# A change to a kernel

A Trainium2 kernel in raw Bass. Each change is traced through the code before it is run; then its result is given, and at the end why.

## The inputs

From the reference program:

~~~python
kernel_name = 'mk_flamingo_gated_d4_seqx_r4_61c94e'
~~~

The reference program's inputs, by name, type and shape:

~~~text
x: float32 [2, 1024, 256]
ctx_1024: float32 [2, 154, 256]
mask_BxS2_bk0: bool [2, 154]
g_xattn: float32 [4]
g_ffn: float32 [4]
L0_xattn_w_q: float32 [256, 256]
L0_xattn_w_k: float32 [256, 256]
L0_xattn_w_v: float32 [256, 256]
L0_ffn_Wr: float32 [256, 8]
L0_ffn_W1: float32 [8, 256, 1024]
L0_ffn_b1: float32 [8, 1024]
L0_ffn_W2: float32 [8, 1024, 256]
L0_ffn_b2: float32 [8, 256]
L1_xattn_ln_x_g: float32 [256]
L1_xattn_ln_x_b: float32 [256]
L1_xattn_ln_l_g: float32 [256]
L1_xattn_ln_l_b: float32 [256]
L1_xattn_q_gamma: float32 [64]
L1_xattn_k_gamma: float32 [64]
L1_xattn_W_q: float32 [256, 256]
L1_xattn_W_kv: float32 [256, 512]
L1_xattn_W_out: float32 [256, 256]
L1_xattn_b_out: float32 [256]
L1_ffn_W1: float32 [8, 256, 512]
L1_ffn_b1: float32 [8, 512]
L1_ffn_W3: float32 [8, 256, 512]
L1_ffn_b3: float32 [8, 512]
L1_ffn_W2: float32 [8, 512, 256]
L1_ffn_b2: float32 [8, 256]
L1_ffn_Wg: float32 [256, 8]
L1_ffn_bg: float32 [8]
L1_ffn_Wf: float32 [256, 256]
L1_ffn_bf: float32 [256]
L2_xattn_w_sim: float32 [768]
L2_xattn_b_sim: float32 [1]
L2_xattn_W_qv: float32 [1024, 256]
L2_xattn_b_qv: float32 [256]
L2_ffn_gate_w: float32 [8, 256]
L2_ffn_gate_b: float32 [8]
L2_ffn_rms_w: float32 [8]
L2_ffn_w1: float32 [8, 256, 512]
L2_ffn_b1: float32 [8, 512]
L2_ffn_w2: float32 [8, 512, 256]
L2_ffn_b2: float32 [8, 256]
L3_xattn_ln_g: float32 [256]
L3_xattn_ln_b: float32 [256]
L3_xattn_Wq: float32 [256, 1024]
L3_xattn_Wkv: float32 [256, 2048]
L3_xattn_Wm: float32 [256, 1024]
L3_xattn_Wo: float32 [1024, 256]
L3_xattn_bo: float32 [256]
L3_ffn_wg: float32 [32, 256]
L3_ffn_w1: float32 [32, 256, 256]
L3_ffn_w2: float32 [32, 256, 256]
L3_ffn_w3: float32 [32, 256, 256]
L3_ffn_sw1: float32 [256, 256]
L3_ffn_sw2: float32 [256, 256]
L3_ffn_sw3: float32 [256, 256]
~~~

## The kernel

This version passes the check below. Parts that the changes do not touch are left out, as marked.

~~~python
from contextlib import ExitStack, contextmanager
import concourse.bass as bass
from concourse import mybir
F32 = mybir.dt.float32
F32R = mybir.dt.float32r
I32 = mybir.dt.int32
U32 = mybir.dt.uint32
ALU = mybir.AluOpType
ACT = mybir.ActivationFunctionType
AX = mybir.AxisListType
P = 128
BATCH, SEQ, D = 2, 1024, 256
# ... lines 13 to 22 left out
    def __init__(self, engine, sem, first=0):
        self.engine, self.sem, self.first, self.n = engine, sem, first, 0
# ... lines 25 to 47 left out
def row_statistics(dve, chip, sem, first, source, twice=False):
# ... lines 49 to 55 left out
def aggregate(dve, sem, first, stats, mean, inv_std, small, twice=False):
# ... lines 57 to 96 left out
    def sb(name, shape, dtype=F32):
        return stack.enter_context(nc.sbuf_tensor(f"{stage}_{name}", shape, dtype))
# ... lines 99 to 101 left out
    def sem(name):
        semaphores.append(nc.alloc_semaphore(name=f"{stage}_{name}"))
        return semaphores[-1]
# ... lines 105 to 113 left out
        sb, _, _ = scope(nc, stack, "chip", clear=False)
# ... lines 115 to 125 left out
        self.before = sb("before", [P, P])
# ... lines 127 to 131 left out
def setup(nc, chip, I):
    with ExitStack() as stack:
        sb, psum, sem = scope(nc, stack, "setup")
# ... lines 135 to 139 left out
        def _(sp):
# ... lines 141 to 144 left out
            sp.dma_start(chip.gates[:, 0:4], I["g_xattn"].partition_broadcast(P)).then_inc(loaded, 16)
            sp.dma_start(chip.gates[:, 4:8], I["g_ffn"].partition_broadcast(P)).then_inc(loaded, 16)
# ... lines 147 to 177 left out
def l0_attention(nc, chip, I):
    with ExitStack() as stack:
        sb, psum, sem = scope(nc, stack, "l0a")
# ... lines 181 to 282 left out
        def _(dve):
# ... lines 284 to 295 left out
            def run(i, more):
# ... lines 297 to 305 left out
                for u in range(BATCH):
                    t = i + u * BATCH_TILES
                    step = Steps(dve, dve_steps, i * 6 + 3 * u)
                    step(dve.reciprocal(factor[:, u:u + 1], total[:, u:u + 1]))
# ... lines 310 to 315 left out
def spread(ap, n):
    return ap.unsqueeze(2).to_broadcast([ap.shape[0], ap.shape[1], n])
# ... lines 318 to 374 left out
def show_slots(dve, step, sem, place, slot, lane, column, lanes, columns, ids, at_column, of_token, at_lane):
# ... lines 376 to 379 left out
    step(dve.tensor_tensor(at_column, spread(column, width), columns.unsqueeze(1).to_broadcast([P, entries, width]), ALU.is_equal))
    step(dve.tensor_tensor(of_token, at_column, spread(ids, width), ALU.mult))
    for n in range(0, entries, TABLE_CHUNK):
        dve.tensor_tensor(at_lane[:, n:n + TABLE_CHUNK, :], spread(lane[:, n:n + TABLE_CHUNK], P),
                          lanes.unsqueeze(1).to_broadcast([P, TABLE_CHUNK, P]), ALU.is_equal).then_inc(sem, 1)
# ... lines 385 to 391 left out
def token_table(dve, step, sums, own, spare, table):
    step(dve.scalar_tensor_tensor(spare, sums, 0.0, own.to_broadcast([P, sums.shape[1]]), ALU.is_equal, ALU.mult))
# ... lines 394 to 419 left out
def mean_offsets(dve, step, chip, offset, p_sums):
    experts = offset.shape[2]
    step(dve.tensor_tensor(offset, spread(chip.mean[:], experts), p_sums.unsqueeze(1).to_broadcast([P, TILES, experts]), ALU.mult))
def l0_ffn(nc, chip, I):
# ... lines 424 to 431 left out
    with ExitStack() as stack:
        sb, psum, sem = scope(nc, stack, "l0f")
# ... lines 434 to 458 left out
        (loaded, b_loaded, b2_loaded, zeroed, rows_kept, constants, norm_steps, b1_turned, b1_kept, routed, exped, chose, ranked, route_steps,
         lanes_shown, inverted, tabled, placed, x_loaded, x_turned, x_kept, h_done, h_kept, y_done, y_kept, y_stored, added, y_free, passed) = (sem(n) for n in (
            "loaded", "b_loaded", "b2_loaded", "zeroed", "rows_kept", "constants", "norm_steps", "b1_turned", "b1_kept", "routed", "exped", "chose", "ranked",
            "route_steps", "lanes_shown", "inverted", "tabled", "placed", "x_loaded", "x_turned", "x_kept", "h_done", "h_kept", "y_done", "y_kept",
            "y_stored", "added", "y_free", "passed"))
# ... lines 464 to 471 left out
        def _(sp):
# ... lines 473 to 482 left out
            sp.dma_start(b2[:], I["L0_ffn_b2"].partition_broadcast(P)).then_inc(b2_loaded, 16)
# ... lines 484 to 530 left out
        def _(pe):
# ... lines 532 to 538 left out
            invert_slots(pe, p_route[:, 384:384 + SLOT_TILES], at_lane[:], of_token[:], lanes_shown).then_inc(inverted, 1)
# ... lines 540 to 549 left out
            with pe.Fori(0, E // 2) as i:
                for u in range(2):
                    pe.wait_ge(w_loaded[u], i * 32 + 32)
                    pe.sem_inc(passed, 1)
# ... lines 554 to 592 left out
        def _(dve):
# ... lines 594 to 608 left out
            step(dve.reciprocal(weight[:], weight[:]))
# ... lines 610 to 621 left out
            dve.wait_ge(inverted, 1)
# ... lines 623 to 643 left out
def l1_ffn(nc, chip, I):
# ... lines 645 to 651 left out
    with ExitStack() as stack:
        sb, psum, sem = scope(nc, stack, "l1f")
# ... lines 654 to 684 left out
        (loaded, b_loaded, b2_loaded, zeroed, rows_kept, constants, norm_steps, b_turned, b_kept, routed, exped, chose,
         ranked, route_steps, lanes_shown, inverted, placed, x_loaded, x_turned, x_kept, h_done, h3_kept, h13_kept,
         h_kept, y_done, y_kept, y_stored, all_stored, y_free, passed, mix_steps, mixed_turned, mixed_kept, out_done,
         added, biased) = (sem(n) for n in (
            "loaded", "b_loaded", "b2_loaded", "zeroed", "rows_kept", "constants", "norm_steps", "b_turned", "b_kept",
            "routed", "exped", "chose", "ranked", "route_steps", "lanes_shown", "inverted", "placed", "x_loaded",
            "x_turned", "x_kept", "h_done", "h3_kept", "h13_kept", "h_kept", "y_done", "y_kept", "y_stored",
            "all_stored", "y_free", "passed", "mix_steps", "mixed_turned", "mixed_kept", "out_done", "added", "biased"))
# ... lines 693 to 705 left out
        def _(sp):
            sp.dma_start(wg[:], I["L1_ffn_Wg"].rearrange("(c p) e -> p c e", p=P)).then_inc(loaded, 16)
            sp.dma_start(bg[:], I["L1_ffn_bg"].partition_broadcast(P)).then_inc(loaded, 16)
            for n, b in enumerate(("L1_ffn_b1", "L1_ffn_b3")):
                sp.dma_start(b13_rows[n * E * FC:(n + 1) * E * FC, :], I[b].rearrange("e (c p) -> (e c) p", p=P)).then_inc(b_loaded, 16)
            sp.dma_start(gbf[:], I["L1_ffn_bf"].partition_broadcast(P)).then_inc(b2_loaded, 16)
            sp.dma_start(b2[:], I["L1_ffn_b2"].partition_broadcast(P)).then_inc(b2_loaded, 16)
# ... lines 713 to 770 left out
        def _(pe):
# ... lines 772 to 778 left out
            invert_slots(pe, p_route[:, 384:384 + SLOT_TILES], at_lane[:], of_token[:], lanes_shown).then_inc(inverted, 1)
# ... lines 780 to 789 left out
            with pe.Fori(0, E // 2) as i:
                for u in range(2):
                    pe.wait_ge(w_loaded[u], i * 48 + 48)
                    pe.sem_inc(passed, 1)
# ... lines 794 to 861 left out
        def _(dve):
# ... lines 863 to 870 left out
            step(dve.tensor_tensor(logits[:], logits[:], bg[:].unsqueeze(1).to_broadcast([P, TILES, E]), ALU.add))
# ... lines 872 to 881 left out
            step(dve.reciprocal(total[:], total[:]))
            step(dve.tensor_tensor(weight[:], weight[:], total[:].unsqueeze(1).to_broadcast([P, K, TILES]), ALU.mult))
# ... lines 884 to 894 left out
            dve.wait_ge(inverted, 1)
            step(dve.tensor_copy(signed[:], p_route[:, 384:384 + SLOT_TILES]))
            step(dve.scalar_tensor_tensor(padding[:], signed[:], 0.0, own[:].to_broadcast([P, SLOT_TILES]), ALU.is_equal, ALU.mult))
# ... lines 898 to 913 left out
            for t in range(0, TILES, 4):
                dve.tensor_tensor(chip.x[:, t:t + 4, :], chip.x[:, t:t + 4, :], gbf[:].unsqueeze(1).to_broadcast([P, 4, D]), ALU.add
# ... lines 916 to 952 left out
def l2_attention(nc, chip, I):
    with ExitStack() as stack:
        sb, psum, sem = scope(nc, stack, "l2a")
# ... lines 956 to 983 left out
        def _(sp):
            sp.dma_start(wsim_rows[:], I["L2_xattn_w_sim"].rearrange("(c p) -> c p", p=P)).then_inc(loaded, 16)
            sp.dma_start(b_sim[:], I["L2_xattn_b_sim"].rearrange("(a d) -> a d", a=1)).then_inc(loaded, 16)
            sp.dma_start(b_qv[:], I["L2_xattn_b_qv"].partition_broadcast(P)).then_inc(loaded, 16)
# ... lines 988 to 1121 left out
        def _(pool):
            pool.wait_ge(gb_made, 1)
            for i in range(STEPS):
                pool.wait_ge(staged, 2 * i + 2)
                pool.tensor_tensor(pair(chip.x, i), pair(chip.x, i), b_qv[:].unsqueeze(1).to_broadcast([P, BATCH, D]), ALU.add
# ... lines 1127 to 1134 left out
        def _(dve):
# ... lines 1136 to 1146 left out
            def scale(i):
                dve.wait_ge(exped, 2 * i + 2)
                step = Steps(dve, scaled, 2 * i)
                step(dve.reciprocal(factor[:, i % 2, :], total[:, i % 2, :]))
# ... lines 1151 to 1200 left out
            step(dve.reciprocal(inv_sums[:], pa[:, 1, 0:BATCH]))
# ... lines 1202 to 1209 left out
def l2_ffn(nc, chip, I):
    E, F = 8, 512
    FC = F // P
    BLOCK = 512
    BLOCKS = TOKENS // BLOCK
    with ExitStack() as stack:
        sb, psum, sem = scope(nc, stack, "l2f")
# ... lines 1217 to 1224 left out
        hidden = sb("hidden", [P, FC, BLOCK])
        hidden_hi, hidden_lo = sb("hidden_hi", [P, 2, FC, BLOCK], F32R), sb("hidden_lo", [P, 2, FC, BLOCK], F32R)
# ... lines 1227 to 1232 left out
        w_hi_made, w_lo_made, x_hi_made, x_lo_made, lo_made, passed = (sem(n) for n in ("w_hi_made", "w_lo_made", "x_hi_made", "x_lo_made", "lo_made", "passed"))
# ... lines 1234 to 1245 left out
        def _(sp):
# ... lines 1247 to 1249 left out
            sp.dma_start(gate_b[:], I["L2_ffn_gate_b"].partition_broadcast(P)).then_inc(loaded, 16)
            sp.dma_start(rms_w[:], I["L2_ffn_rms_w"].partition_broadcast(P)).then_inc(loaded, 16)
# ... lines 1252 to 1258 left out
        def _(pool):
            with pool.Fori(0, E // 2) as i:
                for u in range(2):
                    pool.wait_ge(w_loaded[u], i * 32 + 32)
                    pool.wait_ge(y_done, i * (4 * BLOCKS) + (2 * (u + 1) * BLOCKS + 1))
                    pool.sem_inc(passed, 1)
                    pool.tensor_copy(w_hi[:, u, :, :], w[:, u, :, :]).then_inc(w_hi_made, 1)
        @block.tensor
        def _(pe):
# ... lines 1268 to 1281 left out
            def run(i, more):
                first = more
                def make_hidden(n):
# ... lines 1285 to 1290 left out
                    tokens = slice(b * BLOCK, (b + 1) * BLOCK)
# ... lines 1292 to 1320 left out
        def _(act):
            turn_act(act, chip, turn, p_h)
            act.wait_ge(gate_kept, 3)
            for b in range(BLOCKS):
                tokens = slice(b * BLOCK, (b + 1) * BLOCK)
# ... lines 1326 to 1344 left out
        def _(dve):
# ... lines 1346 to 1355 left out
            for b in range(BLOCKS):
                tokens = slice(b * BLOCK, (b + 1) * BLOCK)
# ... lines 1358 to 1362 left out
            step(dve.tensor_tensor(logits[:], p_s[:, 1, 0:TILES * E].rearrange("p (t e) -> p t e", e=E),
                                   gate_b[:].unsqueeze(1).to_broadcast([P, TILES, E]), ALU.add))
# ... lines 1365 to 1368 left out
            step(dve.tensor_tensor(logits[:], logits[:], rms_w[:].unsqueeze(1).to_broadcast([P, TILES, E]), ALU.mult))
# ... lines 1370 to 1373 left out
            step(dve.tensor_copy(y[:], b2_sum[:].unsqueeze(1).to_broadcast([P, TILES, D])))
# ... lines 1375 to 1400 left out
            step(dve.reciprocal(weight[:], weight[:]))
            step(dve.tensor_scalar(other[:], weight[:], 1e-6, None, ALU.add))
            step(dve.reciprocal(other[:], other[:]))
# ... lines 1404 to 1410 left out
HEAD = 64
KEYS = SEQ + CTX
KEY_CHUNKS = 10
BLOCK = 512
BLOCKS_PER_BATCH = SEQ // BLOCK
# ... lines 1416 to 1419 left out
FIRST_OUT, LAST_OUT = ("o0", "o1", "o2", "o3"), ("o4", "o5", "o6", "o7")
OWN_FIRST, OWN_LAST = ("e0", "e1", "e2", "e3"), ("e4", "e5", "e6", "e7")
def key_chunk(c):
    if c < BATCH_TILES:
        return c * P, P
    row, rows = CHUNKS[c - BATCH_TILES]
    return SEQ + row, rows
def part_columns(part):
    if part == "kc":
        return slice(SEQ, KEYS)
    return slice(int(part[1]) * BLOCK, (int(part[1]) + 1) * BLOCK)
def head_rows(h):
    return (slice(0, HEAD), slice(HEAD, P)) if h == 0 else (slice(HEAD, P), slice(0, HEAD))
def extra_rows(h):
    return slice(HEAD, HEAD + 8) if h == 0 else slice(0, 8)
def second_rows(h):
    return slice(0, HEAD + 8) if h == 0 else slice(0, P)
class Uses:
    def __init__(self, names, done, read, maxima):
        self.names, self.done, self.read, self.maxima = names, done, read, maxima
    def bank(self, name):
        return self.names.index(name) % 2
    def done_with(self, name):
        return self.done + (self.names.index(name) + 1)
    def read_before(self, name):
        return self.read + self.names.index(name) // 2
    def read_with(self, name):
        return self.read + (self.names.index(name) // 2 + 1)
class Attention:
    def __init__(self, sb, psum, sem, projected, gate, split=False, out_t=None):
        self.gate, self.split = gate, split
        self.lag = 4 if split else 2
        self.slots_together = 1 if split else 2
        self.pt_slots = 5 if split else 4
        self.exp_slots = 4
        self.prepares = 8 if split else 7
        self.q1 = sb("q1", [P, 2, 2, SEQ], F32R)
        self.q2 = sb("q2", [P, 2, 2, SEQ], F32R)
        self.k1 = sb("k1", [P, 2, 2, KEYS], F32R)
        self.k2 = sb("k2", [P, 2, 2, KEYS], F32R)
        self.v = sb("v", [P, 2, KEY_CHUNKS, 2, HEAD + 1], F32R if split else F32)
        self.pt = sb("pt", [P, 4, BLOCK])
        if split:
            self.v_lo = sb("v_lo", [P, 2, KEY_CHUNKS, 2, HEAD + 1], F32R)
            self.pt_hi, self.pt_lo = sb("pt_hi", [P, self.pt_slots, BLOCK], F32R), sb("pt_lo", [P, self.pt_slots, BLOCK], F32R)
            self.v_kept, self.lo_made = sem("v_kept"), sem("lo_made")
# ... lines 1466 to 1474 stand in the diff
        self.first_banks = (banks[:, 0:3, :], banks[:, 3:6, :])
        self.side = psum("side", [P, 2, 512])
        self.side_read = [sem("side_read0"), sem("side_read1")]
# ... lines 1478 to 1486 stand in the diff
            self.order = list(Q_PARTS + V_PARTS + FIRST_OUT + ("nA",) + LAST_OUT + ("nB",))
        else:
            self.order = list(FIRST_OUT + ("nA",) + LAST_OUT + ("nB",))
        self.prologue = Uses(self.first_order, 0, 0, 0)
    def uses_before(self, unit):
        first, each = len(self.first_order), len(self.order)
        return unit * each + first, unit * (each // 2) + first // 2
    def cycle(self, unit):
        done, read = self.uses_before(unit)
        return Uses(self.order, done, read, unit * 16 + 16)
    def last(self, unit):
        done, read = self.uses_before(unit)
        return Uses(list(FIRST_OUT + LAST_OUT + OWN_FIRST), done, read, 0)
    def epilogue(self, unit):
        done, read = self.uses_before(unit)
        return Uses(list(OWN_LAST), done + 12, read + 6, 0)
class Projection:
    def __init__(self, pe, act, dve, kept, keys_ready, w_out_ready, w_out):
        self.pe, self.act, self.dve, self.kept, self.keys_ready = pe, act, dve, kept, keys_ready
        self.w_out_ready, self.w_out = w_out_ready, w_out
class Mask:
    def __init__(self, row, ones, columns):
        self.row, self.ones, self.columns = row, ones, columns
def attention_prepare(pool, chip, a):
    ones = lambda ap: pool.memset(ap.bitcast(F32), 1.0).then_inc(a.prepared, 1)
    zeros = lambda ap: pool.memset(ap.bitcast(F32), 0.0).then_inc(a.prepared, 1)
    ones(a.k2[HEAD:HEAD + 8, :, 0, :])
    zeros(a.k2[0:HEAD, :, 1, :])
    zeros(a.q2[0:HEAD, :, 1, :])
    pool.wait_ge(a.prepared, 2)
    ones(a.k2[0:8, :, 1, :])
    ones(a.v[:, :, :, :, HEAD:HEAD + 1])
    if a.split:
        zeros(a.v_lo[:, :, :, :, HEAD:HEAD + 1])
    zeros(a.out_t[:, 1, :])
    pool.tensor_scalar(a.minus[:], chip.ident[0:8, 0:8], -1.0, None, ALU.mult).then_inc(a.prepared, 1)
def is_first(unit):
    return isinstance(unit, int) and unit == 0
def number(unit, g):
    return unit * GROUPS + (g + 1)
def side_pe(pe, chip, a, uses, name, unit, u, project):
    bank = a.side[:, uses.bank(name), :]
    if not (isinstance(unit, int) and uses is a.prologue and uses.read_before(name) == 0):
        pe.wait_ge(a.side_read[uses.bank(name)], uses.read_before(name))
    if name[0] == "n":
        h = "AB".index(name[1])
        pe.wait_ge(a.maxed, uses.maxima + 8 * (h + 1))
        ins = pe.transpose(bank[0:8, 0:P], a.maxima[:, h * 8:h * 8 + 8], chip.ident[:])
    elif name[0] == "o":
        t = int(name[1])
        if t == 0:
            pe.wait_ge(a.ot_done, number(unit, -3) + 3)
            project.w_out_ready(pe, unit, u)
        if t == 4:
            pe.wait_ge(a.ot_done, number(unit, -1) + 3)
        ins = pe.matmul(bank[:, 0:D], a.out_t[:, 1 - u, t * P:(t + 1) * P], project.w_out(unit), start=True, stop=True)
    elif name[0] == "e":
        t = int(name[1])
        if t % 4 == 0:
            pe.wait_ge(a.ot_done, number(unit, 1 if t == 0 else 3) + 3)
            project.w_out_ready(pe, unit + 1, 1 - u)
        ins = pe.matmul(bank[:, 0:D], a.out_t[:, u, t * P:(t + 1) * P], project.w_out(unit + 1), start=True, stop=True)
# ... lines 1549 to 1551 left out
def scores_pe(pe, a, unit, u, n, mask, uses, project):
# ... lines 1553 to 1562 left out
    for c in range(3):
        at, end = c * BLOCK, min((c + 1) * BLOCK, KEYS)
# ... lines 1565 to 1584 left out
def attention_pe(pe, chip, a, unit, u, uses, project, mask=None, following=True):
    slots = side_slots(bool(a.parts))
    pe.wait_ge(a.k_doubled, unit * 96 + 96)
    before = uses.read
# ... lines 1589 to 1592 left out
    def multiply_values(unit, u, n):
        b, h, c = n // 20, (n // 10) % 2, n % 10
        row, rows = key_chunk(c)
        if a.split:
# ... lines 1597 to 1599 left out
        if c == 0:
            pe.wait_ge(a.o_kept, number(unit, n // 10))
        slot = n % a.pt_slots
        parts = ((a.v, a.pt_hi), (a.v_lo, a.pt_hi), (a.v, a.pt_lo)) if a.split else ((a.v, a.pt),)
        for k, (v, pt) in enumerate(parts):
            ins = pe.matmul(a.o_bank[0:HEAD + 1, :], v[0:rows, u, c, h, :], pt[0:rows, slot, :],
                            start=c == 0 and k == 0, stop=c == KEY_CHUNKS - 1 and k == len(parts) - 1)
        ins.then_inc(a.pv_done, 1)
    def multiply_keys(n):
# ... lines 1609 to 1611 left out
        queries = slice(b * BLOCK, (b + 1) * BLOCK)
# ... lines 1613 to 1624 left out
    for at in range(0, SLOTS_OF_UNIT, a.slots_together):
# ... lines 1626 to 1630 left out
        for n in together:
            if n >= a.lag:
                multiply_values(unit, u, n - a.lag)
            elif not is_first(unit):
                multiply_values(unit - 1, 1 - u, SLOTS_OF_UNIT + n - a.lag)
    if not following:
        for n in range(SLOTS_OF_UNIT - a.lag, SLOTS_OF_UNIT):
            multiply_values(unit, u, n)
def attention_act(act, a, unit, u, uses, scale, project, mask=None, following=True):
    slots = side_slots(bool(a.parts))
    for n in range(SLOTS_OF_UNIT):
        b, h, c = n // 20, (n // 10) % 2, n % 10
        row, rows = key_chunk(c)
        act.wait_ge(a.pv_done, unit * SLOTS_OF_UNIT + (n + 1))
        act.wait_ge(a.st_done, unit * SLOTS_OF_UNIT + (n + 1))
        if n % 10 == a.lag and n > 10:
            keep_group(act, a, unit, n // 10 - 1)
        if n == a.lag and not is_first(unit):
            keep_group(act, a, unit - 1, GROUPS - 1)
        bias = mask.columns[0:rows, u * 2 + c - 8:u * 2 + c - 7] if mask is not None and c >= 8 else 0.0
        if a.split:
# ... lines 1652 to 1662 left out
def keep_group(act, a, unit, g):
    act.wait_ge(a.pv_done, unit * SLOTS_OF_UNIT + (10 * (g + 1) + a.pt_slots))
    act.wait_ge(a.ot_done, number(unit, g) + 1)
    act.copy(a.out[0:HEAD + 1, g % 2, :], a.o_bank[0:HEAD + 1, :]).then_inc(a.o_kept, 1)
def keep_part_act(act, a, uses, name, unit, u):
# ... lines 1668 to 1671 left out
    if name[0] == "v":
        j = int(name[1])
        for c in (2 * j, 2 * j + 1):
            _, rows = key_chunk(c)
            ins = act.copy(a.v[0:rows, u, c, :, 0:HEAD],
                           bank[0:rows, (c % 2) * P:(c % 2 + 1) * P].rearrange("p (h d) -> p h d", h=2))
        ins.then_inc(a.v_kept if a.split else a.side_read[uses.bank(name)], 1)
        return
    to, columns = (a.q1 if name[0] == "q" else a.k1), part_columns(name)
    for h in range(2):
        hi, _ = head_rows(h)
        act.copy(to[hi, u, h, columns], bank[hi, 0:columns.stop - columns.start]).then_inc(a.hi_kept, 1)
def keep_part_dve(dve, a, uses, name, unit, u):
    bank = a.side[:, uses.bank(name), :]
    if name[0] == "n":
        h = "AB".index(name[1])
        dve.wait_ge(a.side_done, uses.done_with(name))
        dve.tensor_tensor(a.q2[extra_rows(h), u, h, :].rearrange("p (t q) -> p t q", q=P),
                          bank[0:8, 0:P].unsqueeze(1).to_broadcast([8, 8, P]), spread(a.minus[:], P), ALU.mult
                          ).then_inc(a.side_read[uses.bank(name)], 1)
        return
    if name[0] == "v" and a.split:
        j = int(name[1])
        dve.wait_ge(a.v_kept, unit * 5 + (j + 1))
        for c in (2 * j, 2 * j + 1):
            _, rows = key_chunk(c)
            ins = dve.tensor_tensor(a.v_lo[0:rows, u, c, :, 0:HEAD],
                                    bank[0:rows, (c % 2) * P:(c % 2 + 1) * P].rearrange("p (h d) -> p h d", h=2),
                                    a.v[0:rows, u, c, :, 0:HEAD].bitcast(F32), ALU.subtract)
        ins.then_inc(a.side_read[uses.bank(name)], 1)
    if name not in Q_PARTS:
        return
    columns = part_columns(name)
    dve.wait_ge(a.hi_kept, unit * 10 + 2 * (Q_PARTS.index(name) + 1))
    for h in range(2):
        hi, other = head_rows(h)
        source = a.q1 if name[0] == "q" else a.k1
        out = a.q2[hi, u, h, columns] if name[0] == "q" else a.k1[other, u, h, columns]
        ins = dve.tensor_tensor(out, bank[hi, 0:columns.stop - columns.start], source[hi, u, h, columns].bitcast(F32), ALU.subtract)
    ins.then_inc(a.side_read[uses.bank(name)], 1)
def add_output(dve, chip, a, uses, name, u):
    t = int(name[1]) + u * BATCH_TILES
    dve.wait_ge(a.side_done, uses.done_with(name))
    dve.scalar_tensor_tensor(chip.x[:, t, :], a.side[:, uses.bank(name), 0:D], a.gate, chip.x[:, t, :],
                             ALU.mult, ALU.add).then_inc(a.side_read[uses.bank(name)], 1)
def largest(dve, a, unit, n):
    banks = a.s_bank if unit is not None else a.first_banks[n % 2]
    dve.wait_ge(a.scored, (n + 1) if unit is None else unit * 16 + (n + 1))
    dve.tensor_reduce(a.maxima[:, n:n + 1], banks.rearrange("p a b -> p (a b)")[:, 0:KEYS], AX.X, ALU.max).then_inc(a.maxed, 1)
# ... lines 1721 to 1729 stand in the diff
                if name[0] in "oe":
                    add_output(dve, chip, a, uses, name, 1 - u if name[0] == "o" else u)
                else:
                    keep_part_dve(dve, a, uses, name, unit + 1, 1 - u)
        if following:
            if project.dve is not None:
                project.dve(dve, unit + 1, 1 - u, n)
            for m in range(16):
                if score_slot(m) == n:
                    largest(dve, a, unit + 1, m)
        if a.split:
            slot, rows = n % a.pt_slots, key_chunk(n % 10)[1]
# ... lines 1742 to 1767 stand in the diff
    for g in range(GROUPS - 1):
        scale_group(pool, a, number(unit, g), g, u)
# ... lines 1770 to 1783 stand in the diff
        act.mul(a.out[0:HEAD, 1, n * P:(n + 1) * P], chip.ones[0:HEAD, :], 0.0)
        ins = act.copy(a.out[HEAD:HEAD + 1, 1, n * P:(n + 1) * P], chip.ones[HEAD:HEAD + 1, :])
    ins.then_inc(a.o_kept, 1)
# ... lines 1787 to 1793 stand in the diff
        scale_group(pool, a, k, 3, 1)
def double_parts(sp, a, unit, u):
    for j, name in enumerate(Q_PARTS):
        sp.wait_ge(a.hi_kept, unit * 10 + 2 * (j + 1))
        columns = part_columns(name)
        for h in range(2):
            hi, other = head_rows(h)
            if name[0] == "q":
                sp.dma_start(a.q1[other, u, h, columns].bitcast(F32), a.q1[hi, u, h, columns].bitcast(F32)).then_inc(a.q_doubled, 16)
            else:
                sp.dma_start(a.k2[hi, u, h, columns].bitcast(F32), a.k1[hi, u, h, columns].bitcast(F32)).then_inc(a.k_doubled, 16)
def first_maxima_pe(pe, chip, a, project, mask=None):
    for name in a.parts:
        side_pe(pe, chip, a, a.prologue, name, 0, 0, project)
    for h in range(2):
        for m in range(8):
            scores_pe(pe, a, None, 0, 8 * h + m, mask, a.prologue, project)
        side_pe(pe, chip, a, a.prologue, "n" + "AB"[h], 0, 0, project)
    pe.wait_ge(a.prepared, a.prepares)
def first_maxima_dve(dve, a):
    for h in range(2):
        for m in range(8):
            largest(dve, a, None, 8 * h + m)
        dve.wait_ge(a.prepared, a.prepares)
        keep_part_dve(dve, a, a.prologue, "n" + "AB"[h], 0, 0)
def attention_units(engine, pairs, cycle):
    units = BATCH * pairs
    cycle(0, 0, True)
    if pairs > 2:
        with engine.Fori(0, pairs - 2) as i:
            cycle(i * BATCH + 1, 1, True)
            cycle(i * BATCH + 2, 0, True)
    cycle(units - 3, 1, True)
    cycle(units - 2, 0, True)
    cycle(units - 1, 1, False)
BIAS_STEPS = TILES // 2
def add_bias_pool(pool, chip, turn, gb_made, gb):
    pool.wait_ge(gb_made, 1)
    pool.wait_ge(turn.staged, TILES)
    for t in range(0, TILES, 2):
        pool.tensor_tensor(chip.x[:, t:t + 2, :], chip.x[:, t:t + 2, :], gb.unsqueeze(1).to_broadcast([P, 2, D]), ALU.add
                           ).then_inc(gb_made, 1)
def l1_attention(nc, chip, I):
    PAIRS = 2
    INNER = 2 * HEAD * PAIRS
    HEADS = 2 * PAIRS
    CT = 2 * BATCH
    SCALE = HEAD ** -0.5
    OFF = 1e30
    with ExitStack() as kept_stack:
        sb, _, sem = scope(nc, kept_stack, "l1a")
# ... lines 1845 to 1852 left out
        with ExitStack() as stack:
# ... lines 1854 to 1878 left out
            def _(sp):
                for k, name in enumerate(("ln_x_g", "ln_x_b", "ln_l_g", "ln_l_b")):
                    sp.dma_start(rows_in[2 * k:2 * k + 2, :], I["L1_xattn_" + name].rearrange("(c p) -> c p", p=P)).then_inc(loaded, 16)
                for k, name in enumerate(("q_gamma", "k_gamma")):
                    for h in range(2):
                        sp.dma_start(rows_in[8 + k:9 + k, h * HEAD:(h + 1) * HEAD],
                                     I["L1_xattn_" + name].rearrange("(a d) -> a d", a=1)).then_inc(loaded, 16)
                sp.dma_start(mask_bytes[:], I["mask_BxS2_bk0"].rearrange("b c -> (b c)").rearrange("(a d) -> a d", a=1)).then_inc(loaded, 16)
                sp.dma_start(gb[:], I["L1_xattn_b_out"].partition_broadcast(P)).then_inc(loaded, 16)
# ... lines 1888 to 2002 left out
            def _(dve):
# ... lines 2004 to 2021 left out
                def add_squares(n):
# ... lines 2023 to 2025 left out
                    dve.tensor_reduce(sums[0:rows, n, first // HEAD:2 * HEADS],
                                      squares[0:rows, n % 2, first:2 * INNER].rearrange("p (h d) -> p h d", d=HEAD), AX.X, ALU.add
                                      ).then_inc(reduced, 1)
                def find_roots(half_of):
# ... lines 2030 to 2032 left out
                    step(dve.tensor_scalar(part(sums), part(sums), HEAD * 1e-16, None, ALU.max))
                    inverse_root(dve, step, part(inv), part(sums), 1.0 / HEAD, 0.0, (part(value), part(half)))
                def scale_tile(n):
# ... lines 2036 to 2038 left out
                    part = qk[0:rows, t, first:2 * INNER].rearrange("p (h d) -> p h d", d=HEAD)
                    dve.tensor_tensor(part, part, spread(inv[0:rows, n, first // HEAD:2 * HEADS], HEAD), ALU.mult).then_inc(scaled, 1)
# ... lines 2041 to 2049 left out
        with ExitStack() as stack:
            sb, psum, sem = scope(nc, stack, "l1a2")
            a = Attention(sb, psum, sem, projected=False, gate=chip.gates[:, 1:2],
                                  out_t=chip.xn[:, 0:8, :].rearrange("p (u t) d -> p u (t d)", u=2))
# ... lines 2054 to 2061 left out
            def keep_hi_act(act, unit, u, n):
                if 2 <= n < 7:
                    name = Q_PARTS[n - 2]
                    to = a.q1 if name[0] == "q" else a.k1
                    for h in range(2):
                        hi, _ = head_rows(h)
                        act.copy(to[hi, u, h, part_columns(name)], source_of(name, unit // 2, u)[hi]).then_inc(a.hi_kept, 1)
                if n == 7:
                    for h in range(2):
                        at = unit // 2 * P + h * HEAD
                        act.copy(a.v[:, u, 0:8, h, 0:HEAD], v_all[:, u * 8:u * 8 + 8, at:at + HEAD])
                        for c in range(2):
                            rows = CHUNKS[c][1]
                            act.copy(a.v[0:rows, u, 8 + c, h, 0:HEAD], v_all[0:rows, TILES + 2 * u + c, at:at + HEAD])
            def keep_lo_dve(dve, unit, u, n):
                if not 2 <= n < 7:
                    return
                name = Q_PARTS[n - 2]
                dve.wait_ge(a.hi_kept, unit * 10 + 2 * (n - 1))
                for h in range(2):
                    hi, other = head_rows(h)
                    columns = part_columns(name)
                    hi_values = (a.q1 if name[0] == "q" else a.k1)[hi, u, h, columns].bitcast(F32)
                    out = a.q2[hi, u, h, columns] if name[0] == "q" else a.k1[other, u, h, columns]
                    ins = dve.tensor_tensor(out, source_of(name, unit // 2, u)[hi], hi_values, ALU.subtract)
                ins.then_inc(lo_kept, 1)
            project = Projection(
                pe=None, act=keep_hi_act, dve=keep_lo_dve, kept=None,
                keys_ready=lambda pe, unit, uses: pe.wait_ge(lo_kept, unit * 5 + 5),
                w_out_ready=lambda pe, unit, u: None,
                w_out=lambda unit: wo[:, max(unit - 1, 0) // 2, :])
            uses_of = lambda unit, following: (a.cycle if following else a.last)(unit)
            @block.tensor
            def _(pe):
                pe.sem_inc(a.pv_done, a.pt_slots)
                pe.wait_ge(wo_loaded, 16)
                first_maxima_pe(pe, chip, a, project, mask)
                attention_units(pe, PAIRS, lambda unit, u, following: attention_pe(
                    pe, chip, a, unit, u, uses_of(unit, following), project, mask, following))
                last = BATCH * PAIRS - 1
                for name in OWN_LAST:
                    side_pe(pe, chip, a, a.epilogue(last), name, last, 1, project)
            @block.scalar
            def _(act):
                attention_start_act(act, chip, a)
                for n in range(8):
                    keep_hi_act(act, 0, 0, n)
                attention_units(act, PAIRS, lambda unit, u, following: attention_act(
                    act, a, unit, u, uses_of(unit, following), SCALE, project, mask, following))
            @block.vector
            def _(dve):
                for n in range(8):
                    keep_lo_dve(dve, 0, 0, n)
                first_maxima_dve(dve, a)
                attention_units(dve, PAIRS, lambda unit, u, following: attention_dve(
                    dve, chip, a, unit, u, uses_of(unit, following), project, following))
                attention_end(None, dve, None, a, BATCH * PAIRS - 1)
                for name in OWN_LAST:
                    add_output(dve, chip, a, a.epilogue(BATCH * PAIRS - 1), name, 1)
            @block.gpsimd
# ... lines 2122 to 2128 stand in the diff
            @block.sync
            def _(sp):
                double_parts(sp, a, 0, 0)
                attention_units(sp, PAIRS, lambda unit, u, following: attention_sync(sp, a, unit, u, following))
                attention_end(sp, None, None, a, BATCH * PAIRS - 1)
def l3_attention(nc, chip, I):
    PAIRS = 8
    INNER = 2 * HEAD * PAIRS
    SCALE = HEAD ** -0.5
    with ExitStack() as stack:
        sb, psum, sem = scope(nc, stack, "l3a")
        w = sb("w", [P, 4, DC, P])
        wo = sb("wo", [P, D])
        ln_rows, ln = sb("ln_rows", [2 * DC, P]), sb("ln", [P, 2 * DC])
        gb = sb("gb", [P, D])
        a = Attention(sb, psum, sem, projected=True, gate=chip.gates[:, 3:4], split=True)
        turn = TurnSemaphores(sem, "t")
        loaded, norm_steps, gb_made, ln_turned, ln_kept, w_loaded, wo_loaded = (sem(n) for n in (
            "loaded", "norm_steps", "gb_made", "ln_turned", "ln_kept", "w_loaded", "wo_loaded"))
        block = stack.enter_context(nc.Block())
        def load_weights(sp, pair):
            for k, (name, at) in enumerate((("L3_xattn_Wq", 0), ("L3_xattn_Wkv", 0), ("L3_xattn_Wkv", INNER), ("L3_xattn_Wm", 0))):
                sp.dma_start(w[:, k, :, :], I[name].rearrange("(c p) n -> p c n", p=P)[:, :, bass.ds(pair * P + at, P)]).then_inc(w_loaded, 16)
        def load_w_out(sp, pair):
            sp.dma_start(wo[:], I["L3_xattn_Wo"][bass.ds(pair * P, P), :]).then_inc(wo_loaded, 16)
        def project_pe(pe, bank, name, unit, u):
            if name == "q0" and u == 0:
                first = isinstance(unit, int) and unit == 0
                pe.wait_ge(w_loaded, 64 if first else unit * 32 + 96)
            base = u * SEQ
            if name[0] == "v":
                for chunk in (2 * int(name[1]), 2 * int(name[1]) + 1):
                    at, rows = key_chunk(chunk)
                    out = bank[0:rows, (chunk % 2) * P:(chunk % 2 + 1) * P]
                    for c in range(DC):
                        tokens = chip.xt[:, c, base + at:base + at + rows] if at < SEQ else \
                            chip.ctxt[:, c, u * CTX + at - SEQ:u * CTX + at - SEQ + rows]
                        ins = pe.matmul(out, tokens, w[:, 2 if at < SEQ else 3, c, :], start=c == 0, stop=c == DC - 1)
                return ins
            k = {"q": 0, "k": 1}[name[0]]
            if name == "kc":
                out, source, at, k = bank[:, 0:CTX], chip.ctxt, u * CTX, 3
            else:
                out, source, at = bank[:, 0:BLOCK], chip.xt, base + int(name[1]) * BLOCK
            for c in range(DC):
                ins = pe.matmul(out, w[:, k, c, :], source[:, c, at:at + out.shape[1]], start=c == 0, stop=c == DC - 1)
            return ins
# ... lines 2176 to 2183 left out
        def _(sp):
            sp.dma_start(ln_rows[0:DC, :], I["L3_xattn_ln_g"].rearrange("(c p) -> c p", p=P)).then_inc(loaded, 16)
            sp.dma_start(ln_rows[DC:2 * DC, :], I["L3_xattn_ln_b"].rearrange("(c p) -> c p", p=P)).then_inc(loaded, 16)
            sp.dma_start(gb[:], I["L3_xattn_bo"].partition_broadcast(P)).then_inc(loaded, 16)
# ... lines 2188 to 2208 left out
            cycle(BATCH * PAIRS - 1, 1, False, None)
            attention_end(sp, None, None, a, BATCH * PAIRS - 1)
        @block.tensor
        def _(pe):
            pe.sem_inc(a.pv_done, a.pt_slots)
            pe.wait_ge(loaded, 48)
            pe.transpose(a.side[:, 0, 0:2 * DC], ln_rows[:], chip.ident[0:2 * DC, 0:2 * DC]).then_inc(ln_turned, 1)
            turn_pe(pe, chip, turn, a.banks)
            pe.wait_ge(turn.turned_read, TILES)
            pe.wait_ge(wo_loaded, 16)
            first_maxima_pe(pe, chip, a, project)
            attention_units(pe, PAIRS, lambda unit, u, following: attention_pe(
                pe, chip, a, unit, u, (a.cycle if following else a.last)(unit), project, following=following))
            last = BATCH * PAIRS - 1
            for name in OWN_LAST:
                side_pe(pe, chip, a, a.epilogue(last), name, last, 1, project)
        @block.scalar
        def _(act):
            attention_start_act(act, chip, a)
            act.wait_ge(ln_turned, 1)
            act.copy(ln[:], a.side[:, 0, 0:2 * DC]).then_inc(ln_kept, 1)
            act.wait_ge(ln_kept, 1)
            turn_act(act, chip, turn, a.banks, scale=ln[:, 0:DC], bias=ln[:, DC:2 * DC])
            for name in a.parts:
                keep_part_act(act, a, a.prologue, name, 0, 0)
            attention_units(act, PAIRS, lambda unit, u, following: attention_act(
                act, a, unit, u, (a.cycle if following else a.last)(unit), SCALE, project, following=following))
        @block.vector
        def _(dve):
            row_statistics(dve, chip, norm_steps, 0, chip.x, twice=True)
            normalize_dve(dve, chip, turn, chip.x)
            dve.wait_ge(loaded, 48)
            dve.tensor_scalar(gb[:], gb[:], a.gate, None, ALU.mult).then_inc(gb_made, 1)
            dve.sem_inc(a.lo_made, a.exp_slots)
            for name in a.parts:
                keep_part_dve(dve, a, a.prologue, name, 0, 0)
            first_maxima_dve(dve, a)
            dve.wait_ge(gb_made, 1 + BIAS_STEPS)
            attention_units(dve, PAIRS, lambda unit, u, following: attention_dve(
                dve, chip, a, unit, u, (a.cycle if following else a.last)(unit), project, following=following))
            attention_end(None, dve, None, a, BATCH * PAIRS - 1)
            for name in OWN_LAST:
                add_output(dve, chip, a, a.epilogue(BATCH * PAIRS - 1), name, 1)
        @block.gpsimd
        def _(pool):
            attention_prepare(pool, chip, a)
# ... lines 2255 to 2261 stand in the diff
def l3_ffn(nc, chip, I, out):
    E, F, K = 32, 256, 4
    G, KEPT_GROUPS = 8, 4
    FC = F // P
    CAP = TOKENS * K * 5 // (E * 4)
    PIECES = ((0, P), (P, P), (2 * P, CAP - 2 * P))
    PIECE_COLUMNS, WHOLE = len(PIECES), 2
    REST = PIECES[WHOLE][1]
    PAIRS, AT_ONCE = E // 2, 4
    TABLE = E * PIECE_COLUMNS
    ENTRIES = TILES * K
    COLUMN_CHUNK = 16
    FAR = 65536.0
    TAKEN, NEVER = -4.0, -9.0
    TOKEN_AT, WEIGHTS_AT, ROW = D, D + 4, D + 4 + E
    rows = nc.dram_tensor("l3f_rows", [TOKENS + PIECE_COLUMNS * P, ROW], F32, kind="Internal").ap()
    sums = nc.dram_tensor("l3f_sums", [TOKENS + PIECE_COLUMNS * P, D], F32, kind="Internal").ap()
    with ExitStack() as stack:
        sb, psum, sem = scope(nc, stack, "l3f")
        wg_rows, wg = sb("wg_rows", [E, D]), sb("wg", [P, DC, E])
        sw1, sw3, sw2 = sb("sw1", [P, DC, F]), sb("sw3", [P, DC, F]), sb("sw2", [P, FC, D])
        w1, w3, w2 = sb("w1", [P, 2, DC, F]), sb("w3", [P, 2, DC, F]), sb("w2", [P, 2, FC, D])
        empty = sb("empty", [P, PIECE_COLUMNS, ROW])
        x_ext = sb("x_ext", [P, TILES, ROW])
        probs = sb("probs", [P, TILES, E])
        scores, chosen = sb("scores", [P, TILES, E]), sb("chosen", [P, TILES, E])
        open_scores, left_scores = sb("open_scores", [P, TILES, E + K]), sb("left_scores", [P, TILES, E + K])
        groups, left_groups = sb("groups", [P, TILES, G + K]), sb("left_groups", [P, TILES, G + K])
        largest_groups, largest_scores, places = (sb(n, [P, TILES, 8]) for n in ("largest_groups", "largest_scores", "places"))
        closed = sb("closed", [P, TILES, G])
        restart, bases, rank, upto = (sb(n, [P, E, TILES]) for n in ("restart", "bases", "rank", "upto"))
        best, total = sb("best", [P, TILES]), sb("total", [P, TILES])
        slot, lane, column_of = (sb(n, [P, TILES, K], I32) for n in ("slot", "lane", "column_of"))
        lanes, columns, ids, own = sb("lanes", [P, P], I32), sb("columns", [P, TABLE], I32), sb("ids", [P, TILES]), sb("own", [P, TABLE])
        of_token = sb("of_token", [P, ENTRIES, TABLE], F32R)
        at_lane = sb("at_lane", [P, ENTRIES, P], F32R)
        spare, table = sb("spare", [P, TABLE]), sb("table", [P, TABLE + 2 * PIECE_COLUMNS], I32)
        in_index, rest_index = sb("in_index", [P, 2, WHOLE], I32), sb("rest_index", [P, PAIRS], I32)
        rest_weight, rest_tile = sb("rest_weight", [REST, 2, PAIRS]), sb("rest_tile", [P, D])
        token_index, row_weight = sb("token_index", [P, 2, PIECE_COLUMNS], I32), sb("row_weight", [P, 2, WHOLE])
        z_silu, z_hidden = (chip.xn[:, n:n + 4, :].rearrange("p (f a) d -> p f (a d)", f=FC) for n in (0, 4))
        x_rows, xt = sb("x_rows", [P, 2, WHOLE, ROW]), sb("xt", [P, 2, DC, CAP])
        silu, hidden, y_rows = sb("silu", [P, FC, CAP]), sb("hidden", [P, FC, CAP]), sb("y_rows", [P, 2, 3, D])
        rest_flat = at_lane[:].bitcast(F32).rearrange("p n l -> p (n l)")[:, 0:PAIRS * ROW]
        rest_rows = rest_flat.rearrange("p (i r) -> p i r", r=ROW)
        p_xt, p_h, p_y = psum("p_xt", [P, DC, 512]), psum("p_h", [P, 4, 512]), psum("p_y", [P, 2, 512])
        turn = TurnSemaphores(sem, "t")
        (loaded, s_loaded, zeroed, constants, norm_steps, wg_turned, wg_kept, routed, exped, chose, ranked,
         route_steps, rows_kept, columns_shown, tokens_shown, lanes_shown, inverted, tabled, indexed, z_done,
         z_silu_kept, z_kept, z_out, z_added, x_turned, xt_kept, h_done, silu_kept, h_kept, y_done, y_kept, y_free,
         summed, based, copied, meta_kept, weighed, probs_kept, taken) = (sem(n) for n in (
            "loaded", "s_loaded", "zeroed", "constants", "norm_steps", "wg_turned", "wg_kept", "routed", "exped",
            "chose", "ranked", "route_steps", "rows_kept", "columns_shown", "tokens_shown", "lanes_shown", "inverted",
# ... lines 2315 to 2320 left out
        rest_indexed, rest_ready, rest_kept, passed = sem("rest_indexed"), sem("rest_ready"), sem("rest_kept"), sem("passed")
# ... lines 2322 to 2423 left out
        def _(pe):
# ... lines 2425 to 2477 left out
            ins.then_inc(inverted, 1)
# ... lines 2479 to 2481 left out
            def turn_rows(e, u, i):
                pe.wait_ge(x_loaded[u], i * (16 * WHOLE) + 16 * WHOLE)
                pe.wait_ge(rest_kept, i + 1)
                pe.sem_inc(passed, 1)
# ... lines 2486 to 2518 left out
        def _(act):
# ... lines 2520 to 2539 left out
            def run(e, u, i, more):
# ... lines 2541 to 2544 left out
                if more and u == 0:
                    act.wait_ge(x_turned, e + 2)
                    act.wait_ge(rest_ready, i + 2)
                    act.sem_inc(passed, 1)
# ... lines 2549 to 2558 left out
        def _(dve):
# ... lines 2560 to 2572 left out
            step(dve.reciprocal(total[:], total[:]))
# ... lines 2574 to 2599 left out
            step(dve.tensor_tensor(open_scores[:, :, 0:E].rearrange("p t (g n) -> p t g n", g=G), scores[:].rearrange("p t (g n) -> p t g n", g=G),
                                   closed[:].unsqueeze(3).to_broadcast([P, TILES, G, E // G]), ALU.subtract))
# ... lines 2602 to 2607 left out
            step(dve.reciprocal(total[:], total[:]))
# ... lines 2609 to 2626 left out
            for n in range(0, ENTRIES, COLUMN_CHUNK):
                dve.tensor_tensor(of_token[:, n:n + COLUMN_CHUNK, :], spread(flat_column[:, n:n + COLUMN_CHUNK], TABLE),
                                  columns[:].unsqueeze(1).to_broadcast([P, COLUMN_CHUNK, TABLE]), ALU.is_equal).then_inc(columns_shown, 1)
                for m in range(n, n + COLUMN_CHUNK, TABLE_CHUNK):
                    dve.tensor_tensor(at_lane[:, m:m + TABLE_CHUNK, :], spread(flat_lane[:, m:m + TABLE_CHUNK], P),
                                      lanes[:].unsqueeze(1).to_broadcast([P, TABLE_CHUNK, P]), ALU.is_equal).then_inc(lanes_shown, 1)
            shared_add(1)
            shared_mult(2)
            dve.wait_ge(inverted, 1)
# ... lines 2636 to 2653 left out
            def run(e, u, i, more):
# ... lines 2655 to 2665 left out
                dve.sem_inc(passed, 1)
# ... lines 2667 to 2696 left out
    arrays, I = {}, {}
# ... lines 2698 to 2700 left out
        I[name] = nc.dram_tensor(f"in_{name}", a.shape, mybir.dt.from_np(a.dtype), kind="ExternalInput").ap()
# ... lines 2702 to 2705 left out
~~~

## The check

Each version is built for the chip and then run in the instruction-level simulator with its race detector on. The run must end, and the outputs must be finite and agree with the reference within bounds. A version can fail by a data race, a semaphore race, a deadlock, NaN or inf, wrong values, a read of memory that it has not written, or a refusal by the build. The simulator fills memory that was never written with NaN and refuses most reads of bytes that still belong to an earlier tile.

## Change 1, to the kernel above

~~~diff
--- before.py
+++ after.py
@@ -1466,9 +1466,7 @@
         self.maxima = sb("maxima", [P, 16])
         self.minus = sb("minus", [8, 8])
         self.out = sb("out", [P, 2, BLOCK])
-        self.totals = sb("totals", [P, BLOCK // P])
-        self.inverse = sb("inverse", [1, BLOCK])
-        self.shared = sb("shared", [P, BLOCK])
+        self.shared = sb("shared", [HEAD, 2, BLOCK])
         self.out_t = sb("out_t", [P, 2, SEQ]) if out_t is None else out_t
         self.banks = banks = psum("banks", [P, 6, 512])
         self.s_bank, self.st_bank, self.o_bank = banks[:, 0:3, :], banks[:, 3:5, :], banks[:, 5, :]
@@ -1478,9 +1476,8 @@
         self.prepared, self.side_done, self.hi_kept = sem("prepared"), sem("side_done"), sem("hi_kept")
         self.q_doubled, self.k_doubled = sem("q_doubled"), sem("k_doubled")
         self.scored, self.maxed, self.st_done, self.exped = sem("scored"), sem("maxed"), sem("st_done"), sem("exped")
-        self.pv_done, self.o_kept, self.moved = sem("pv_done"), sem("o_kept"), sem("moved")
-        self.inverted, self.returned, self.row_returned = sem("inverted"), sem("returned"), sem("row_returned")
-        self.spread_done, self.ot_done, self.passed = sem("spread_done"), sem("ot_done"), sem("passed")
+        self.pv_done, self.o_kept = sem("pv_done"), sem("o_kept")
+        self.inverted, self.spread_out, self.ot_done, self.passed = sem("inverted"), sem("spread_out"), sem("ot_done"), sem("passed")
         self.parts = Q_PARTS + V_PARTS if projected else ()
         self.first_order = list(self.parts + ("nA", "nB"))
         if projected:
@@ -1721,9 +1718,9 @@
 def attention_dve(dve, chip, a, unit, u, uses, project, following=True):
     slots = side_slots(bool(a.parts))
     for n in range(SLOTS_OF_UNIT):
-        if n == 12:
+        if n == a.lag + 1:
             invert_group(dve, a, number(unit, -1), 3)
-        if n > 10 and n % 10 == (7 if a.split else 6):
+        if n > 10 and n % 10 == a.lag + 1:
             invert_group(dve, a, number(unit, n // 10 - 1), n // 10 - 1)
         for name, slot in slots.items():
             if slot == n and name in uses.names:
@@ -1742,26 +1739,19 @@
             dve.wait_ge(a.exped, unit * SLOTS_OF_UNIT + (n + 1 + 2))
             dve.tensor_tensor(a.pt_lo[0:rows, slot, :], a.pt[0:rows, n % 4, :], a.pt_hi[0:rows, slot, :].bitcast(F32),
                               ALU.subtract).then_inc(a.lo_made, 1)
-def move_totals(sp, a, k, g):
-    sp.wait_ge(a.o_kept, k + 1)
-    sp.dma_start(a.totals[:], a.out[HEAD:HEAD + 1, g % 2, :]).then_inc(a.moved, 16)
+def spread_inverse(sp, a, k, g):
     sp.wait_ge(a.inverted, k + 1)
-    sp.wait_ge(a.spread_done, k + 1)
-    sp.dma_start(a.inverse[:], a.totals[:]).then_inc(a.returned, 16)
-    sp.wait_ge(a.returned, k * 16 + 16)
-    sp.sem_inc(a.row_returned, 1)
+    sp.dma_start(a.shared[:, g % 2, :], a.out[HEAD:HEAD + 1, g % 2, :].unsqueeze(1).to_broadcast([1, HEAD, BLOCK])).then_inc(a.spread_out, 16)
 def invert_group(dve, a, k, g):
-    dve.wait_ge(a.moved, k * 16 + 16)
-    dve.reciprocal(a.totals[:], a.totals[:]).then_inc(a.inverted, 1)
+    dve.wait_ge(a.o_kept, k + 1)
+    totals = a.out[HEAD:HEAD + 1, g % 2, :]
+    dve.reciprocal(totals, totals).then_inc(a.inverted, 1)
 def scale_group(pool, a, k, g, parity):
     pool.wait_ge(a.ot_done, k + 2)
-    pool.wait_ge(a.returned, k * 16 + 16)
     pool.sem_inc(a.passed, 1)
-    pool.partition_broadcast(a.shared[0:HEAD, :], a.inverse[:], channels=HEAD).then_inc(a.spread_done, 1)
-    pool.wait_ge(a.spread_done, k + 2)
-    pool.sem_inc(a.passed, 1)
+    pool.wait_ge(a.spread_out, k * 16 + 16)
     b, (hi, _) = g // 2, head_rows(g % 2)
-    pool.tensor_tensor(a.out_t[hi, parity, b * BLOCK:(b + 1) * BLOCK], a.out[0:HEAD, g % 2, :], a.shared[0:HEAD, :],
+    pool.tensor_tensor(a.out_t[hi, parity, b * BLOCK:(b + 1) * BLOCK], a.out[0:HEAD, g % 2, :], a.shared[:, g % 2, :],
                        ALU.mult).then_inc(a.ot_done, 1)
 def attention_pool(pool, a, unit, u):
     scale_group(pool, a, number(unit, -1), 3, 1 - u)
@@ -1770,14 +1760,14 @@
 def attention_sync(sp, a, unit, u, following=True, extra=None):
     if following:
         double_parts(sp, a, unit + 1, 1 - u)
-    move_totals(sp, a, number(unit, -1), 3)
-    move_totals(sp, a, number(unit, 0), 0)
+    spread_inverse(sp, a, number(unit, -1), 3)
+    spread_inverse(sp, a, number(unit, 0), 0)
     if extra is not None:
         extra("v4")
-    move_totals(sp, a, number(unit, 1), 1)
+    spread_inverse(sp, a, number(unit, 1), 1)
     if extra is not None:
         extra("o7")
-    move_totals(sp, a, number(unit, 2), 2)
+    spread_inverse(sp, a, number(unit, 2), 2)
 def attention_start_act(act, chip, a):
     act.sem_inc(a.exped, 2)
     for n in range(BLOCK // P):
@@ -1787,7 +1777,7 @@
 def attention_end(sp, dve, pool, a, last):
     k = number(last, 3)
     if sp is not None:
-        move_totals(sp, a, k, 3)
+        spread_inverse(sp, a, k, 3)
     if dve is not None:
         invert_group(dve, a, k, 3)
     if pool is not None:
@@ -2122,7 +2112,6 @@
             def _(pool):
                 attention_prepare(pool, chip, a)
                 pool.wait_ge(a.prepared, a.prepares)
-                pool.sem_inc(a.spread_done, 1)
                 pool.sem_inc(a.ot_done, 2)
                 attention_units(pool, PAIRS, lambda unit, u, following: attention_pool(pool, a, unit, u))
                 attention_end(None, None, pool, a, BATCH * PAIRS - 1)
@@ -2255,7 +2244,6 @@
             add_bias_pool(pool, chip, turn, gb_made, gb[:])
             pool.wait_ge(gb_made, 1 + BIAS_STEPS)
             pool.wait_ge(a.prepared, a.prepares)
-            pool.sem_inc(a.spread_done, 1)
             pool.sem_inc(a.ot_done, 2)
             attention_units(pool, PAIRS, lambda unit, u, following: attention_pool(pool, a, unit, u))
             attention_end(None, None, pool, a, BATCH * PAIRS - 1)
~~~

### Trace

1. Hunks in order.
- Attention buffers: `totals` and `inverse` go; `shared` becomes `[HEAD, 2, BLOCK]`, two slots of 2 KiB on 64 partitions.
- Semaphores: `moved`, `returned`, `row_returned` and `spread_done` go; `spread_out` arrives.
- `attention_dve`: the inversions move to `n == a.lag + 1` and `n % 10 == a.lag + 1`.
- `move_totals` becomes `spread_inverse`, one broadcasting DMA from row 64 of `a.out`. `invert_group` works in place on that row. `scale_group` loses `partition_broadcast` and waits on `spread_out`.
- `attention_sync` and `attention_end` call the new helper.
- Both pool blocks lose `pool.sem_inc(a.spread_done, 1)`.

2. Space. Per partition, `totals` took 16 B, `inverse` 2 KiB and `shared` 2 KiB; now `shared` takes 4 KiB. The total falls by 16 B, which closes the question.

3. Are the new operands legal? `dve.reciprocal(totals, totals)` runs on `[1, 512]` fp32 at partition 64 in SBUF, a quadrant start, with equal input and output. The DMA source is `[1, 64, 512]` with a zero step in the middle; the destination is `[64, 512]` with partitions in dim 0. Both have 32768 elements. The removed `sp.dma_start(a.totals[:], a.out[HEAD:HEAD+1, ...])` paired `[128, 4]` with `[1, 512]`, so the shapes of the two sides need not be equal. The Trainium skill's DMA page lets a source repeat and forbids only a repeated destination; its slowest non-unit dims are 64 and 64, so the transfer uses 16 engines. The Pool multiply reads `a.out[0:HEAD]` and `a.shared[:, g % 2, :]`, both starting at partition 0 in SBUF.

4. First trip. `number(0, -1)` is 0 with g = 3, so slot 1. `attention_start_act` fills slot 1: rows 0 to 63 with zero, row 64 with ones, then `ins.then_inc(a.o_kept, 1)`. DVE waits `o_kept >= 1` and raises `inverted` to 1. SP waits `inverted >= 1`, and the DMA brings `spread_out` to 16. Pool has `ot_done` at 2 from its own `sem_inc`, waits for 2, then `spread_out >= 16`, and raises `ot_done` to 3. Every byte read has a writer.

5. Middle trips. For unit 0, k = 1, 2, 3 use g = 0, 1, 2 and slots 0, 1, 0. After scale k, `ot_done` is k + 3. `keep_group` for k waits `ot_done >= k + 1`, which is scale k - 2 complete. Does keep k overwrite row 64 while a spread reads it? The slot's previous user is k - 2; scale k - 2 waited for its spread, which waited for its inversion. That closes it. Does spread k overwrite a `shared` slot still being read? Spread k follows inversion k, keep k and scale k - 2, the slot's last reader. That closes too.

6. Does Pool see ACT's rows 0 to 63? The chain is `o_kept`, `inverted`, DMA, `spread_out`. It holds provided that the wait on `spread_out` really proves that spread k has landed.

7. Deadlock from the moved inversions. In `l1_attention` lag is 2: DVE inverts at n = 3, 13, 23, 33, and ACT keeps at n = 2 (from unit 1), 12, 22, 32. At n = 12 ACT wants `pv_done >= 10 + 4`, so values 0 to 9 done, which PE issues by slot 11. In `l3_attention` lag is 4: keeps at 14, 24, 34, inversions at 15, 25, 35, values 0 to 9 by PE slot 13, with `lo_made` from DVE slot 9. Each inversion follows its keep by one slot. The "o4" and "e0" waits on `ot_done` become easier in slots where inversion moved earlier; for `l3_attention` 12 became 5 and 17 became 15. SP keeps the order of `double_parts`, `extra` and the groups. The side-slot tables are left out, but no printed line makes a cycle.

8. Can two spreads be in flight on `spread_out`? Take k = 1 and k = 2 in unit 0. SP's code is `sp.wait_ge(a.inverted, k + 1)` then the DMA, with no wait for completion. Spread 2 needs `inverted >= 3`, from inversion 2, which needs `o_kept >= 3`, from keep 2, which needs `ot_done >= 3`: scale 0 done. Scale 0 proves spread 0 only. Nothing there requires spread 1 to have landed or Pool to have passed `spread_out >= 32`.

9. Does another path order them? PE's `o_kept` wait in `multiply_values` concerns keeps. Its `ot_done` waits are "o0" and "o4", for groups -3 and -1, and "e0" and "e4", for groups 1 and 3 in the last unit. None proves scale (unit, 0) before inversion (unit, 1). Besides `o_kept`, DVE's waits are on scores, side banks, `hi_kept`, `v_kept` and `exped`. In `l1_attention` SP has no `extra` between the two spreads. No chain is found.

10. What does the overlap mean? Pool's wait for spread 1 is `spread_out >= 32`. Spread 0 gave 16. Increments of spread 2 may supply part of the other 16 while some engines of spread 1 are unfinished. The Trainium skill's DMA page says precisely this for two DMAs in flight on one semaphore: the wait can pass early, and each slot in flight needs its own semaphore. It also says that completion is not FIFO per issuing engine, so the shared SP queue does not close it.

11. Did the removed code have this? SP waited `returned >= k * 16 + 16` before the next move, so at most one of these DMAs ran per semaphore. That wait is gone while `shared` has gained a second slot. The two slots keep the bytes of spread k and spread k + 1 apart, but the one counter does not separate their completions.

12. Weighing. Space, operands, first values, slot reuse and progress close. The open fault is the wait on `spread_out`, which increments of spread k or spread k + 1 can meet. About ten slots of work normally separate them, so the values would probably be right, but the ordering is unproved and a detector that looks at order should report it. The forecast is a semaphore race on `spread_out`; the remaining doubt is whether the detector treats DMAs of one queue as completing in order.

Verdict before the run: it fails with a semaphore race (chance of passing: 33 in 100).

### Result

The version failed with a semaphore race.

~~~text
SemaphoreRace: SP (I-4881) increments semaphore 115:l1a2_spread_out from 16 to 32 and is not ordered after Pool (I-4781)'s wait for it >= 16, which can be met by SP (I-4879) (incremented it to 16) and also by this update: on hardware the wait may pass after either.
~~~

## Trying a fix

Steps 8 to 10 found this. SP (I-4879) is spread 0 and SP (I-4881) spread 1; Pool (I-4781) is scale 0 waiting for 16. Keep 1 needs only `ot_done >= 2`, Pool's initial value. One counter per `shared` slot orders each next increment behind scale k.

~~~diff
--- before.py
+++ after.py
@@ -1478,5 +1478,6 @@
         self.scored, self.maxed, self.st_done, self.exped = sem("scored"), sem("maxed"), sem("st_done"), sem("exped")
         self.pv_done, self.o_kept = sem("pv_done"), sem("o_kept")
-        self.inverted, self.spread_out, self.ot_done, self.passed = sem("inverted"), sem("spread_out"), sem("ot_done"), sem("passed")
+        self.inverted, self.ot_done, self.passed = sem("inverted"), sem("ot_done"), sem("passed")
+        self.spread_out = [sem("spread_out0"), sem("spread_out1")]
         self.parts = Q_PARTS + V_PARTS if projected else ()
         self.first_order = list(self.parts + ("nA", "nB"))
@@ -1742,5 +1743,5 @@
 def spread_inverse(sp, a, k, g):
     sp.wait_ge(a.inverted, k + 1)
-    sp.dma_start(a.shared[:, g % 2, :], a.out[HEAD:HEAD + 1, g % 2, :].unsqueeze(1).to_broadcast([1, HEAD, BLOCK])).then_inc(a.spread_out, 16)
+    sp.dma_start(a.shared[:, g % 2, :], a.out[HEAD:HEAD + 1, g % 2, :].unsqueeze(1).to_broadcast([1, HEAD, BLOCK])).then_inc(a.spread_out[g % 2], 16)
 def invert_group(dve, a, k, g):
     dve.wait_ge(a.o_kept, k + 1)
@@ -1750,5 +1751,5 @@
     pool.wait_ge(a.ot_done, k + 2)
     pool.sem_inc(a.passed, 1)
-    pool.wait_ge(a.spread_out, k * 16 + 16)
+    pool.wait_ge(a.spread_out[g % 2], k * 8 + (8 + 8 * (g % 2)))
     b, (hi, _) = g // 2, head_rows(g % 2)
     pool.tensor_tensor(a.out_t[hi, parity, b * BLOCK:(b + 1) * BLOCK], a.out[0:HEAD, g % 2, :], a.shared[:, g % 2, :],
~~~

Slot 1 serves k = 0, 2, 4 with waits 16, 32, 48; slot 0 serves k = 1, 3, 5 with the same waits. Spread k + 2 follows inversion k + 2, keep k + 2, its wait `ot_done >= k + 3` and scale k, so both counters and bytes are ordered. One semaphore is added where the change removed four. A second fault in the moved inversions or the broadcasting DMA could still show, but the recounted chains favour a pass. Chance of passing: 83 in 100.

The patched version passed the check.

The pass confirms the two counters and shows no second fault; the patched version was not run on a chip. The patch cures the fault: each new increment follows the wait for the previous use of its slot. It adds no wait on SP and keeps both slots, the moved inversions and the overlap of neighbouring spreads, for one more semaphore. No other printed place needs the mend. No run tested the moved inversions alone.

## Why change 1 failed

The rule is in the message and in the Trainium skill's DMA page: with two DMAs in flight on one semaphore, a wait can pass before the first has landed. Before the change, `sp.wait_ge(a.returned, k * 16 + 16)` held back the next move; it left with `move_totals`. A chip could multiply by stale `shared` bytes (not run; about ten slots normally separate the spreads).

The trace in hindsight. The forecast was right, by the true cause. Step 8 decided it, showing that keep 2 proves only scale 0; it used spreads 1 and 2, where the message's wait of 16 belongs to k = 0, with the same structure. Step 5 is false in "scale k - 2 waited for its spread" and "That closes it": increments of spread k - 1 can meet that wait, so slot reuse was not closed. Step 12's claim that slot reuse closes falls with it. Step 8's "Scale 0 proves spread 0 only" is false too: by the message, increments of spread 1 can meet scale 0's wait, so scale 0 does not prove even spread 0. Step 6's proviso stated the dependence. Step 7's move from 17 to 15 is that of group 0's inversion; "e0" waits for group 1, whose inversion moved from 27 to 25. Step 7 also rested on left-out side-slot tables; the patched version's pass, with the inversions still moved, bears its progress claim out. Step 12's "values would probably be right" was a guess. The result settles its doubt: the check does not take one SP queue as ordering the completions.

To carry over. When a change removes an issuer's wait between DMAs that share a counting semaphore, check that DMA k + 1's increment is ordered after the wait for DMA k, or after the increments which that wait counts; double-buffered data whose DMAs may overlap and are each waited for separately needs one semaphore per slot, and slot-reuse arguments resting on that wait fall with it.
